# A change to a kernel

A Trainium2 kernel in raw Bass. Each change is traced through the code before it is run; then its result is given, and at the end why.

## The inputs

From the reference program:

~~~python
kernel_name = 'mk_perceiver_d1_seqx_r4_4e488f'
~~~

The reference program's inputs, by name, type and shape:

~~~text
x: float32 [64, 32, 256]
ctx_768: float32 [64, 257, 192]
mask_BxS_bf1: bool [64, 32]
mask_BxS2_bf1: bool [64, 257]
L0_xattn_Wq: float32 [256, 128]
L0_xattn_Wk: float32 [192, 128]
L0_xattn_Wv: float32 [192, 256]
L0_xattn_W_film_in: float32 [256, 512]
L0_xattn_b_film_in: float32 [512]
L0_xattn_W_film_out: float32 [256, 512]
L0_xattn_b_film_out: float32 [512]
L0_xattn_g_norm_in: float32 [256]
L0_xattn_b_norm_in: float32 [256]
L0_xattn_g_norm_out: float32 [256]
L0_xattn_b_norm_out: float32 [256]
L0_xattn_g_ffn: float32 [256]
L0_xattn_b_ffn: float32 [256]
L0_xattn_W1: float32 [256, 1024]
L0_xattn_b1: float32 [1024]
L0_xattn_W2: float32 [1024, 256]
L0_xattn_b2: float32 [256]
L0_xattn_log_dt: float32 [256]
L0_xattn_A_re: float32 [256, 64]
L0_xattn_A_im: float32 [256, 64]
L0_xattn_C_re: float32 [256, 64]
L0_xattn_C_im: float32 [256, 64]
L0_xattn_D_skip: float32 [256]
L0_xattn_mod_gate: float32 []
L0_attn_wq: float32 [256, 256]
L0_attn_wk: float32 [256, 256]
L0_attn_wv: float32 [256, 256]
L0_attn_wo: float32 [256, 256]
L0_ffn_w1: float32 [8, 256, 128]
L0_ffn_b1: float32 [8, 128]
L0_ffn_w2: float32 [8, 128, 256]
L0_ffn_b2: float32 [8, 256]
L0_ffn_centroids: float32 [8, 256]
L0_ffn_w_route: float32 [8, 256]
~~~

## The kernel

This version passes the check below. Parts that the changes do not touch are left out, as marked.

~~~python
from contextlib import ExitStack
import numpy as np
import concourse.bass as bass
from concourse import mybir
from concourse.alu_op_type import AluOpType as ALU
F32 = mybir.dt.float32
I32 = mybir.dt.int32
U8 = mybir.dt.uint8
ACT = mybir.ActivationFunctionType
AXX = mybir.AxisListType.X
ET = mybir.EngineType
NB, T, D = 64, 32, 256
G, DV = 257, 192
H, DH = 4, 32
TOPK, NS = 32, 64
HID, NE = 1024, 8
BT = 128 // T
# ... lines 18 to 35 left out
    def count(self, per, more):
        if self.static:
            v = per * (self.base + self.c) + more
            return v if v > 0 else None
        return self.base * per + (per * self.c + more)
    def half(self, per, more):
        if self.static:
            v = per * ((self.base + self.c) // 2) + more
            return v if v > 0 else None
        return self.base * (per // 2) + (per * (self.c // 2) + more)
def wait(eng, sem, value):
    if value is not None:
        eng.wait_ge(sem, value)
def wait_apart(eng, sem, value, passed):
    wait(eng, sem, value)
    if value is not None and not isinstance(value, int):
        eng.sem_inc(passed, 1)
def build(nc, d, out):
    with ExitStack() as ctx:
# ... lines 55 to 63 left out
        ident = sb("ident", [128, 128])
        sel = sb("sel", [128, T])
        block_mask = sb("block_mask", [128, BT, T])
        wq = sb("wq", [128, 2, 128])
        wk_pad = sb("wk_pad", [128, H, DV])
        film1 = sb("film1", [128, 4 * D])
        film2 = sb("film2", [65, 4 * D])
        w1 = sb("w1", [128, 2, HID])
# ... lines 72 to 75 left out
        gout = sb("gout", [128, D])
# ... lines 77 to 80 left out
        route = sb("route", [128, 2, 2 * NE])
        e_w1 = sb("e_w1", [128, 2, HID])
        e_w2 = expw[:, HID // 128:HID // 128 + NE, :]
        e_b1 = sb("e_b1", [128, NE])
# ... lines 85 to 91 left out
        ctx_n = [sb(f"ctx_n{i}", [128, BT, 2, DV]) for i in range(2)]
        ctx_l = [sb(f"ctx_l{i}", [128, DV]) for i in range(2)]
# ... lines 94 to 97 left out
        at = {"ang": 0}
# ... lines 99 to 111 left out
        qT = sb("qT", [128, 128])
        qk1 = sb("qk1", [128, BT, H, T])
        work = sb("work", [128, BT, G])
        expo = sb("expo", [128, BT, G])
        prob = sb("prob", [128, BT, G])
        am = sb("am", [128, G])
        qk2 = sb("qk2", [65, BT, H, T])
        top = sb("top", [128, BT, TOPK])
        nmax = sb("nmax", [128, BT])
        psum_row = sb("psum_row", [128, BT])
        rsum_row = sb("rsum_row", [128, BT])
        tm_tile = sb("tm_tile", [128, BT])
        wsel = sb("wsel", [128, BT, T])
        amT = sb("amT", [128, 2, 128])
        z = sb("z", [128, DV])
        zT1 = sb("zT1", [128, 128])
        zT2 = sb("zT2", [65, 128])
# ... lines 129 to 134 left out
        hT = over("ang", D)
        act1 = over("ang", HID // 128, 128)
        xt2 = over("ang", D)
        u_c = over("ang", D)
        xb_c = over("ang", D)
        x1 = over("ang", D)
        xl2 = over("ang", D)
# ... lines 142 to 145 left out
        x2 = [over("ang", D) for _ in range(2)]
        nmax_c = sb("nmax_c", [128, 1])
        p_c = sb("p_c", [128, T])
        sum_c = sb("sum_c", [128, 1])
        rsum_c = sb("rsum_c", [128, 1])
        pn_c = sb("pn_c", [128, T])
        pT_c = sb("pT_c", [128, T])
        pT_blk = sb("pT_blk", [128, BT, T])
        xl3 = over("ang", D)
        xT3 = over("ang", D)
        act2 = over("ang", NE, 128)
        acc = [over("ang", D) for _ in range(2)]
        dots = sb("dots", [128, 2 * NE])
        logit = sb("logit", [128, NE])
        best = sb("best", [128, NE])
        nbest = sb("nbest", [128, 1])
        e_d = sb("e_d", [128, NE])
        pg = sb("pg", [128, NE])
        sum_d = sb("sum_d", [128, 1])
        rsum_d = sb("rsum_d", [128, 1])
        gate = sb("gate", [128, NE])
        gateT = sb("gateT", [NE, 128])
        out_sb = [sb(f"out_sb{i}", [128, D]) for i in range(2)]
        bn = [sb(f"bn{i}", [128, 6]) for i in range(4)]
        mv = [sb(f"mv{i}", [128, 2]) for i in range(4)]
        var_in = [sb(f"var_in{i}", [128, 4]) for i in range(4)]
        rstd = [sb(f"rstd{i}", [128, 1]) for i in range(4)]
        nw_h = sb("nw_h", [128, 2 * NT])
        nw_t = sb("nw_t", [128, 2 * NT])
        inorm = sb("inorm", [128, 1])
# ... lines 176 to 211 left out
        S = [pb("S0"), pb("S1")]
        PA = pb("PA")
        B0, B1 = pb("B0"), pb("B1")
        C0 = pb("C0")
        D0, D1 = pb("D0"), pb("D1")
# ... lines 217 to 224 left out
        chains = {n: sem("self_" + n) for n in "tm g0 g1 g2 g3 len bn0 bn1 bn2 bn3 top taken u xhat xf logit best pg rsd yb rsc pn pT".split()}
        passed_v, passed_g = sem("passed_v"), sem("passed_g")
        ld_ctx = [sem("ld_ctx0"), sem("ld_ctx1")]
        st_out = [sem("st_out0"), sem("st_out1")]
# ... lines 229 to 242 left out
        def _(sp):
# ... lines 244 to 283 left out
            def step(a, b, c, dd):
                if a:
                    wait(sp, s["z_v"], a.count(1, -1))
                    at = ld_ctx[a.p]
# ... lines 288 to 316 left out
        def _(pool):
# ... lines 318 to 343 left out
            nc.gpsimd.memset(qk2[64:65, :, :, :], 1.0).then_inc(s["ones_set"], 1)
            nc.gpsimd.memset(zT2[64:65, :], 1.0).then_inc(s["ones_set"], 1)
# ... lines 346 to 355 left out
            def chain(ops, done, name, tile):
                ops = list(ops)
                links = len(ops) - 1
                for k, op in enumerate(ops):
                    ins = op()
                    if k < links:
                        ins.then_inc(chains[name], 1)
                        wait_apart(pool, chains[name], tile.count(links, k + 1), passed_g)
                    else:
                        ins.then_inc(s[done], 1)
            def norm(k, tile):
                wait_apart(pool, s[f"st{k}_v"], tile.count(1, 1), passed_g)
                w, h, y, t = (var_in[k][:, i:i + 1] for i in range(4))
                v = mv[k][:, 1:2]
                chain([lambda: nc.gpsimd.tensor_scalar(h, v, EPS, -0.5, ALU.add, ALU.mult),
                       lambda: nc.gpsimd.tensor_scalar(w, v, EPS, None, ALU.add),
                       *newton(w, h, rstd[k][:, 0:1], t)], f"rs{k}_g", f"g{k}", tile)
            def length(tile):
                w, h, y, t = (var_in[3][:, i:i + 1] for i in range(4))
                v = mv[3][:, 1:2]
                wait_apart(pool, s["rs3_g"], tile.count(1, 1), passed_g)
                chain([lambda: nc.gpsimd.tensor_scalar(h, v, -0.5, None, ALU.mult),
                       *newton(v, h, y, t),
# ... lines 379 to 407 stand in the diff
            run(ET.Pool, step)
        @block.scalar
        def _(act):
            A = nc.scalar.activation
            def copy(dst, src, done):
                A(dst, src, ACT.Copy).then_inc(s[done], 1)
            def gelus(dst, half, bank, bias, mm, done, tile):
                wait(act, s[mm], tile.count(1, 1))
                for k in range(4 * half, 4 * half + 4):
                    ins = A(dst[:, k, :], bank[:, 128 * (k % 4):128 * (k % 4) + 128], ACT.Gelu, bias=bias[:, k:k + 1])
                ins.then_inc(s[done], 1)
            def step(a, b, c, dd):
                one = lambda t: t.count(1, 1)
                def exps(q):
                    wait(act, s["prob_v"], a.count(4, 0))
                    for k in range(2):
                        wait(act, s["nmax_v"], a.count(2, q + 1))
                        wait(act, s["mr1_v"], a.count(4, 2 * q + k + 1))
                        A(expo[:, 2 * q + k, :], S[k][:, 0:G], ACT.Exp, bias=nmax[:, 2 * q + k:2 * q + k + 1], scale=SCALE).then_inc(s["exp_a"], 1)
# ... lines 427 to 465 stand in the diff
                if dd:
                    wait(act, s["gT_mm"], one(dd))
                    copy(gateT[:, :], D0[0:NE, 384:512], "gT_a")
                if b:
                    wait(act, s["hT_mm"], one(b))
# ... lines 471 to 487 stand in the diff
            for j, power in enumerate(WEXP):
                A(ang[:, j, :], s4a[:, 1, :], ACT.Copy, scale=float(power)).then_inc(s["setup_mul"], 1)
            act.wait_ge(s["setup_mul"], NPOW)
            A(ang[:, NPOW:NPOW + NP, :], ang[:, 0:NP, :], ACT.Identity, scale=1 / TWO_PI, bias=phase[:, 0:1])
            A(ang[:, NPOW + NP:2 * NPOW, :], ang[:, NP:NPOW, :], ACT.Identity, scale=1 / TWO_PI, bias=phase[:, 1:2]).then_inc(s["setup_turn"], 1)
            for j, power in enumerate(WEXP):
                ins = A(expw[:, j, :], s4a[:, 0, :], ACT.Exp, scale=float(power))
# ... lines 495 to 498 left out
            A(ang[:, NP:NPOW, :], ang[:, NP:NPOW, :], ACT.Sin, bias=phase[:, 3:4]).then_inc(s["setup_sin"], 1)
# ... lines 500 to 507 left out
        def _(dve):
# ... lines 509 to 515 left out
            for t in range(NT):
                V.bn_stats(bn_x[:, t % 2, :], x_all[:, t, :]).then_inc(s["bn_v"], 1)
# ... lines 518 to 535 left out
            def setup_late():
# ... lines 537 to 588 left out
                wide = lambda v, n: v.rearrange("p (o b) -> p o b", o=1).broadcast_to([128, n, D])
# ... lines 590 to 601 left out
                V.tensor_scalar(qk_w[:, :, :].rearrange("p a b -> p (a b)"), C0[:, :], 0.25, None, ALU.mult).then_inc(s["b1_sb"], 1)
# ... lines 603 to 605 left out
                dve.wait_ge(s["cent_t"], 1)
                V.tensor_copy(route[:, :, NE:2 * NE], S[1][:, 0:2 * NE].rearrange("p (a b) -> p a b", a=2)).then_inc(s["qkw_sb"], 1)
                dve.wait_ge(s["kf_sb"], 1)
            def stats(k, src, tile, done):
                V.bn_stats(bn[k][:, :], src).then_inc(chains[f"bn{k}"], 1)
                wait_apart(dve, chains[f"bn{k}"], tile.count(1, 1), passed_v)
                V.bn_aggr(mv[k][:, :], bn[k][:, :]).then_inc(s[done], 1)
# ... lines 613 to 630 stand in the diff
                        else:
                            wait_apart(dve, chains["taken"], a.count(12, 6 * q + 2 * (r8 - 2) + k + 1), passed_v)
                        V.max(top[:, 2 * q + k, 8 * r8:8 * r8 + 8], work[:, 2 * q + k, :]).then_inc(chains["top"], 1)
# ... lines 634 to 640 stand in the diff
                        wait(dve, s["exp_a"], a.count(4, 2 * q + k + 1))
                        V.scalar_tensor_tensor(prob[:, 2 * q + k, :], work[:, 2 * q + k, :], TAKEN, expo[:, 2 * q + k, :], ALU.is_equal, ALU.mult,
                                               accum_out=psum_row[:, 2 * q + k:2 * q + k + 1]).then_inc(s["prob_v"], 1)
# ... lines 644 to 775 stand in the diff
                    following = Tile(a.base, a.c + 1)
                step(a, b, c, dd, following)
            norm_input(Tile(0, 0))
            step_on(*tiles(0, 0))
            setup_late()
            run(ET.DVE, step_on)
        @block.tensor
        def _(pe):
            MM, TR = nc.tensor.matmul, nc.tensor.transpose
            def transposes(dst, src, done):
                for k in range(2):
                    ins = TR(dst[:, 128 * k:128 * k + 128], src[:, 128 * k:128 * k + 128], ident[:, :])
                ins.then_inc(s[done], 1)
            def step(a, b, c, dd):
                one = lambda t: t.count(1, 1)
                def scores(k):
                    wait(pe, s["qk_a"], one(a))
                    if k == 0:
                        pe_ctx = a.half(N_CTX, N_CTX)
                        wait(pe, ld_ctx[a.p], pe_ctx)
                    if k >= 2:
                        wait(pe, s["mr1_v"], a.count(4, k - 1))
                        wait(pe, s["exp_a"], a.count(4, k - 1))
# ... lines 799 to 842 stand in the diff
                    wait(pe, s["exp_a"], a.count(4, 0))
                    for h in range(H):
# ... lines 845 to 850 stand in the diff
                        for k in range(2):
                            ins = MM(C0[:, D + 128 * m:D + 128 * m + 128], qk_w[:, k, 128 * m:128 * m + 128], xT2[:, 128 * k:128 * k + 128], start=k == 0, stop=k == 1)
# ... lines 853 to 864 stand in the diff
                        rows = slice(T * k, T * k + T)
                        for m in range(2):
# ... lines 867 to 898 stand in the diff
                        for j in range(4):
                            vals = v_c[:, :].rearrange("p (j2 j t) -> p j2 j t", j2=2, j=4)[:, :, j, :]
                            o = C0[T * j:T * j + T, D + 64 * k:D + 64 * k + 64].rearrange("p (a t) -> p a t", a=2)
# ... lines 902 to 924 stand in the diff
                        if k == 4:
# ... lines 926 to 957 stand in the diff
            pe.wait_ge(s["ld_film"], LD_FILM)
            for rows, m, (f_in, f_out) in ((slice(0, 128), 128, (B0, B1)), (slice(128, 192), 64, (D0, D1))):
                for f, bank in enumerate((f_in, f_out)):
                    for k in range(2):
# ... lines 962 to 967 stand in the diff
            ins.then_inc(s["b1_mm"], 1)
            for m in range(2):
                for k in range(2):
                    ins = MM(C0[:, m * D:m * D + D], awq[:, k, 128 * m:128 * m + 128], awk[:, k, :], start=k == 0, stop=k == 1)
            ins.then_inc(s["qkw_mm"], 1)
            pe.wait_ge(s["cent_n"], 1)
            pe.wait_ge(s["b1_sb"], 1)
            for k in range(2):
                ins = TR(S[1][:, NE * k:NE * k + NE], cent[:, 128 * k:128 * k + 128], ident[0:NE, 0:NE])
# ... lines 977 to 981 left out
            MM(D1[0:T, 0:D], one0[:, :], dskip[:, :], start=False, stop=True).then_inc(s["kt_mm"], 1)
# ... lines 983 to 990 left out
def _constants():
# ... lines 992 to 994 left out
    C, S = np.cos(ph), -np.sin(ph)
    one, alt, nil = np.ones((1, T)), ((-1.0) ** np.arange(T))[None], np.zeros((1, T))
# ... lines 997 to 1000 left out
    half = np.repeat([0.0, 1.0], NS)
# ... lines 1002 to 1006 left out
    return {
        "ident": np.eye(128, dtype=f),
        "sel": np.tile(np.eye(T, dtype=f), (H, 1)),
# ... lines 1010 to 1061 left out
~~~

## The check

Each version is built for the chip and then run in the instruction-level simulator with its race detector on. The run must end, and the outputs must be finite and agree with the reference within bounds. A version can fail by a data race, a semaphore race, a deadlock, NaN or inf, wrong values, a read of memory that it has not written, or a refusal by the build. The simulator fills memory that was never written with NaN and refuses most reads of bytes that still belong to an earlier tile.

## Change 1, to the kernel above

~~~diff
--- before.py
+++ after.py
@@ -379,29 +379,31 @@
                        lambda: nc.gpsimd.tensor_scalar(t, rstd[3][:, 0:1], w, y, ALU.mult, ALU.mult),
                        lambda: nc.gpsimd.tensor_scalar(inorm[:, :], t, float(D) ** -0.5, 1e12, ALU.mult, ALU.min)], "inorm_g", "len", tile)
             def step(a, b, c, dd):
-                if a:
-                    wait_apart(pool, s["am_mm"], a.count(1, 0), passed_g)
+                def weights(t, q):
+                    wait_apart(pool, chains["tm"], t.count(1, 1), passed_g)
+                    wait_apart(pool, s["rsum_v"], t.count(2, q + 1), passed_g)
+                    wait_apart(pool, s["am_mm"], t.count(1, 0), passed_g)
+                    for k in (2 * q, 2 * q + 1):
+                        nc.gpsimd.tensor_scalar(wsel[:, k, :], sel[:, :], rsum_row[:, k:k + 1], tm_tile[:, k:k + 1], ALU.mult, ALU.mult).then_inc(s["wsel_g"], 1)
+                if b:
+                    weights(b, 1)
+                if a:
+                    wait_apart(pool, s["wsel_g"], a.count(4, 0), passed_g)
                     nc.gpsimd.tensor_copy(tm_tile[:, :], text_m[:, bass.ds(a.n * BT, BT)]).then_inc(chains["tm"], 1)
+                if c:
+                    norm(2, c)
                 if b:
                     wait_apart(pool, s["x1_v"], b.count(1, 0), passed_g)
                     nc.gpsimd.tensor_tensor(xb_c[:, :], x_all[:, b.n, :], bout[:, :], ALU.add).then_inc(s["xb_g"], 1)
                     norm(0, b)
                     nc.gpsimd.tensor_tensor(xt_b[:, :], xt[:, :], b2[:, :], ALU.add).then_inc(s["xtb_g"], 1)
-                def weights(q):
-                    wait_apart(pool, chains["tm"], a.count(1, 1), passed_g)
-                    wait_apart(pool, s["rsum_v"], a.count(2, q + 1), passed_g)
-                    for k in (2 * q, 2 * q + 1):
-                        nc.gpsimd.tensor_scalar(wsel[:, k, :], sel[:, :], rsum_row[:, k:k + 1], tm_tile[:, k:k + 1], ALU.mult, ALU.mult).then_inc(s["wsel_g"], 1)
-                if a:
-                    weights(0)
+                if a:
+                    weights(a, 0)
                 if c:
                     norm(3, c)
                     length(c)
-                if a:
-                    weights(1)
                 if b:
                     norm(1, b)
-                    norm(2, b)
             step(*tiles(0, 0))
             pool.wait_ge(s["kf_sb"], 1)
             pool.wait_ge(s["ld_w"], LD_W)
@@ -427,39 +429,51 @@
                 if a:
                     wait(act, s["xT_mm"], one(a))
                     copy(xT[:, :], PA[:, 0:D], "xT_a")
+                if dd:
+                    wait(act, s["xT3_mm"], one(dd))
+                    copy(xT3[:, :], D0[:, 0:D], "xT3_a")
+                if a:
+                    wait(act, s["qT_mm"], one(a))
+                    copy(qT[:, :], PA[:, D:D + 128], "qT_a")
+                if dd:
+                    wait(act, s["lg_mm"], one(dd))
+                    copy(dots[:, :], D0[:, D:D + 2 * NE], "dots_a")
+                if a:
+                    wait(act, s["qk_mm"], one(a))
+                    A(qk1[:, :, :, :].rearrange("p b h t -> p h b t"), S[0][:, :].rearrange("p (h b t) -> p h b t", h=H, b=BT), ACT.Copy)
+                    A(qk2[0:64, :, :, :].rearrange("p b h t -> p h b t"), S[1][0:64, :].rearrange("p (h b t) -> p h b t", h=H, b=BT), ACT.Copy).then_inc(s["qk_a"], 1)
+                if b:
+                    wait(act, s["am_mm"], one(b))
+                    copy(am[:, :], PA[:, 0:G], "am_a")
+                if dd:
+                    wait(act, s["nbest_v"], one(dd))
+                    A(e_d[:, :], logit[:, :], ACT.Exp, bias=nbest[:, :]).then_inc(s["ed_a"], 1)
+                if b:
+                    wait(act, s["amT_mm"], one(b))
+                    copy(amT[:, :, :].rearrange("p a b -> p (a b)"), PA[:, 0:256], "amT_a")
+                if a:
+                    exps(0)
+                if b:
+                    wait(act, s["zT_mm"], one(b))
+                    A(zT1[:, :], PA[:, 256:384], ACT.Copy)
+                    A(zT2[0:64, :], PA[0:64, 384:512], ACT.Copy).then_inc(s["zT_a"], 1)
                 if c:
                     wait(act, s["xT2_mm"], one(c))
                     copy(xT2[:, :], C0[:, 0:D], "xT2_a")
-                if a:
-                    wait(act, s["qT_mm"], one(a))
-                    copy(qT[:, :], PA[:, D:D + 128], "qT_a")
-                if c:
                     wait(act, s["v_mm"], one(c))
                     A(xmT[:, :], C0[:, D:2 * D], ACT.Copy)
                     copy(v_c[:, :], C0[:, 0:D], "v_a")
                 if a:
-                    wait(act, s["qk_mm"], one(a))
-                    A(qk1[:, :, :, :].rearrange("p b h t -> p h b t"), S[0][:, :].rearrange("p (h b t) -> p h b t", h=H, b=BT), ACT.Copy)
-                    A(qk2[0:64, :, :, :].rearrange("p b h t -> p h b t"), S[1][0:64, :].rearrange("p (h b t) -> p h b t", h=H, b=BT), ACT.Copy).then_inc(s["qk_a"], 1)
-                if dd:
-                    wait(act, s["xT3_mm"], one(dd))
-                    copy(xT3[:, :], D0[:, 0:D], "xT3_a")
+                    exps(1)
                 if c:
                     wait(act, s["nmaxc_v"], one(c))
                     A(p_c[:, :], C0[:, D:D + T], ACT.Exp, bias=nmax_c[:, :], accum_out=sum_c[:, :]).then_inc(s["pc_a"], 1)
-                if dd:
-                    wait(act, s["lg_mm"], one(dd))
-                    copy(dots[:, :], D0[:, D:D + 2 * NE], "dots_a")
-                if a:
-                    exps(0)
                 if b:
                     wait(act, s["inv_mm"], one(b))
                     copy(yb[:, :], B0[:, D:2 * D], "y_a")
                 if dd:
-                    wait(act, s["nbest_v"], one(dd))
-                    A(e_d[:, :], logit[:, :], ACT.Exp, bias=nbest[:, :]).then_inc(s["ed_a"], 1)
-                if a:
-                    exps(1)
+                    gelus(act2, 0, D1, e_b1, "e1a_mm", "g2a_a", dd)
+                    gelus(act2, 1, D0, e_b1, "e1b_mm", "g2b_a", dd)
                 if c:
                     wait(act, s["r_mm"], one(c))
                     A(r_c[:, :, :, :].rearrange("p j b t -> p b j t"), C0[:, D:2 * D].rearrange("p (b j t) -> p b j t", b=BT, j=2), ACT.Copy).then_inc(s["r_a"], 1)
@@ -471,17 +485,6 @@
                     copy(hT[:, :], B0[:, 0:D], "hT_a")
                     gelus(act1, 0, B1, b1, "w1a_mm", "ga_a", b)
                     gelus(act1, 1, B0, b1, "w1b_mm", "gb_a", b)
-                if dd:
-                    gelus(act2, 0, D1, e_b1, "e1a_mm", "g2a_a", dd)
-                    gelus(act2, 1, D0, e_b1, "e1b_mm", "g2b_a", dd)
-                if a:
-                    wait(act, s["am_mm"], one(a))
-                    copy(am[:, :], PA[:, 0:G], "am_a")
-                    wait(act, s["amT_mm"], one(a))
-                    copy(amT[:, :, :].rearrange("p a b -> p (a b)"), PA[:, 0:256], "amT_a")
-                    wait(act, s["zT_mm"], one(a))
-                    A(zT1[:, :], PA[:, 256:384], ACT.Copy)
-                    A(zT2[0:64, :], PA[0:64, 384:512], ACT.Copy).then_inc(s["zT_a"], 1)
             act.wait_ge(s["ld_s4"], LD_S4)
             A(logdt[:, :], logdt[:, :], ACT.Exp).then_inc(s["setup_dt"], 1)
             act.wait_ge(s["setup_ang"], 1)
@@ -613,18 +616,18 @@
             def norm_input(t):
                 V.tensor_scalar(xln[t.p][:, :], x_all[:, t.n, :], mean_x[:, t.n, 0:1], rs_x[:, 0, bass.ds(t.n, 1)], ALU.subtract, ALU.mult).then_inc(s["xln_v"], 1)
                 V.tensor_scalar(xhat[t.p][:, :], x_all[:, t.n, :], mean_x[:, t.n, 0:1], rs_x[:, 1, bass.ds(t.n, 1)], ALU.subtract, ALU.mult).then_inc(chains["xhat"], 1)
-            TOP_AT = ((0, 2, 6, 8), (4, 10, 12, 14))
+            TOP_AT = ((0, 2, 4, 8), (6, 10, 12, 14))
             def step(a, b, c, dd, following):
                 one = lambda t: t.count(1, 1)
-                def first(q):
+                def first(a, q):
                     for k in range(2):
                         wait_apart(dve, s["sc_mm"], a.count(4, 2 * q + k + 1), passed_v)
                         V.max(top[:, 2 * q + k, 0:8], S[k][:, 0:G]).then_inc(chains["top"], 1)
-                    wait(dve, chains["top"], a.count(16, 4 * q + 2))
+                    wait(dve, chains["top"], a.count(16, TOP_AT[q][0] + 2))
                     V.tensor_scalar(nmax[:, 2 * q:2 * q + 2], top[:, 2 * q:2 * q + 2, 0], -SCALE, None, ALU.mult).then_inc(s["nmax_v"], 1)
                     for k in range(2):
                         V.match_replace(work[:, 2 * q + k, :], top[:, 2 * q + k, 0:8], S[k][:, 0:G], TAKEN).then_inc(s["mr1_v"], 1)
-                def top8(q, r8):
+                def top8(a, q, r8):
                     for k in range(2):
                         if r8 == 1:
                             wait_apart(dve, s["mr1_v"], a.count(4, 2 * q + k + 1), passed_v)
@@ -634,7 +637,7 @@
                     for k in range(2):
                         wait_apart(dve, chains["top"], a.count(16, TOP_AT[q][r8] + k + 1), passed_v)
                         V.match_replace(work[:, 2 * q + k, :], top[:, 2 * q + k, 8 * r8:8 * r8 + 8], work[:, 2 * q + k, :], TAKEN).then_inc(chains["taken"], 1)
-                def probs(q):
+                def probs(a, q):
                     wait(dve, s["am_mm"], a.count(1, 0))
                     for k in range(2):
                         wait(dve, chains["taken"], a.count(12, 6 * q + 4 + k + 1))
@@ -644,132 +647,148 @@
                     wait(dve, s["prob_v"], a.count(4, 2 * q + 2))
                     wait(dve, s["wsel_g"], a.count(4, 2 * q - 2))
                     V.reciprocal(rsum_row[:, 2 * q:2 * q + 2], psum_row[:, 2 * q:2 * q + 2]).then_inc(s["rsum_v"], 1)
+                def gated(ks):
+                    for k in ks:
+                        bank = (D1, D0)[k // 2 % 2][:, k % 2 * D:k % 2 * D + D]
+                        wait(dve, s["eo_mm"], dd.count(NE + 1, min(k // 2 * 2 + 2, NE + 1)))
+                        if k == 0:
+                            wait(dve, s["gate_v"], one(dd))
+                            V.scalar_tensor_tensor(acc[0][:, :], bank, gate[:, 0:1], x2[dd.p][:, :], ALU.mult, ALU.add).then_inc(s["acc_v"], 1)
+                        elif k == 1:
+                            V.tensor_scalar(acc[1][:, :], bank, gate[:, 1:2], None, ALU.mult).then_inc(s["acc_v"], 1)
+                        else:
+                            wait(dve, s["acc_v"], dd.count(NE + 1, k - 1))
+                            if k < NE:
+                                V.scalar_tensor_tensor(acc[k % 2][:, :], bank, gate[:, k:k + 1], acc[k % 2][:, :], ALU.mult, ALU.add).then_inc(s["acc_v"], 1)
+                            else:
+                                V.tensor_tensor(acc[0][:, :], bank, acc[0][:, :], ALU.add).then_inc(s["acc_v"], 1)
+                if dd:
+                    wait(dve, s["rs3_g"], one(dd))
+                    V.tensor_scalar(xl3[:, :], x2[dd.p][:, :], mv[3][:, 0:1], rstd[3][:, 0:1], ALU.subtract, ALU.mult).then_inc(s["xl3_v"], 1)
+                if b:
+                    top8(b, 1, 3)
+                if c:
+                    wait(dve, s["rs1_g"], one(c))
+                    V.tensor_scalar(u_c[:, :], xt2[:, :], mv[1][:, 0:1], rstd[1][:, 0:1], ALU.subtract, ALU.mult).then_inc(chains["u"], 1)
+                if b:
+                    probs(b, 1)
+                if c:
+                    wait(dve, chains["u"], c.count(2, 1))
+                    V.tensor_tensor(u_c[:, :], u_c[:, :], gout[:, :], ALU.mult).then_inc(chains["u"], 1)
+                if dd:
+                    wait(dve, s["dots_a"], one(dd))
+                    wait(dve, s["inorm_g"], one(dd))
+                    V.scalar_tensor_tensor(logit[:, :], dots[:, NE:2 * NE], inorm[:, :], dots[:, 0:NE], ALU.mult, ALU.add).then_inc(chains["logit"], 1)
+                if c:
+                    wait(dve, chains["u"], c.count(2, 2))
+                    wait(dve, s["xb_g"], one(c))
+                    V.tensor_tensor(x1[:, :], u_c[:, :], xb_c[:, :], ALU.add).then_inc(s["x1_v"], 1)
+                if dd:
+                    wait_apart(dve, chains["logit"], one(dd), passed_v)
+                    V.max(best[:, :], logit[:, :]).then_inc(chains["best"], 1)
+                if c:
+                    wait_apart(dve, s["x1_v"], one(c), passed_v)
+                    V.bn_stats(bn[2][:, :], x1[:, :]).then_inc(chains["bn2"], 1)
+                if dd:
+                    wait(dve, chains["best"], one(dd))
+                    V.tensor_scalar(nbest[:, :], best[:, 0:1], -1.0, None, ALU.mult).then_inc(s["nbest_v"], 1)
+                if c:
+                    wait_apart(dve, chains["bn2"], one(c), passed_v)
+                    V.bn_aggr(mv[2][:, :], bn[2][:, :]).then_inc(s["st2_v"], 1)
+                if a:
+                    first(a, 0)
+                if dd:
+                    wait(dve, s["ed_a"], one(dd))
+                    V.scalar_tensor_tensor(pg[:, :], logit[:, :], best[:, 1:2], e_d[:, :], ALU.is_ge, ALU.mult, accum_out=sum_d[:, :]).then_inc(chains["pg"], 1)
+                if b:
+                    wait(dve, s["z_mm"], one(b))
+                    V.scalar_tensor_tensor(z[:, :], ctx_l[b.p][:, :], am[:, G - 1:G], PA[:, 0:DV], ALU.mult, ALU.add).then_inc(s["z_v"], 1)
+                if dd:
+                    wait(dve, chains["pg"], one(dd))
+                    V.reciprocal(rsum_d[:, :], sum_d[:, :]).then_inc(chains["rsd"], 1)
                 if c:
                     wait(dve, s["rs2_g"], one(c))
                     V.tensor_scalar(xl2[:, :], x1[:, :], mv[2][:, 0:1], rstd[2][:, 0:1], ALU.subtract, ALU.mult).then_inc(s["xl2_v"], 1)
                 if dd:
-                    wait(dve, s["rs3_g"], one(dd))
-                    V.tensor_scalar(xl3[:, :], x2[dd.p][:, :], mv[3][:, 0:1], rstd[3][:, 0:1], ALU.subtract, ALU.mult).then_inc(s["xl3_v"], 1)
+                    wait(dve, chains["rsd"], one(dd))
+                    V.tensor_scalar(gate[:, :], pg[:, :], rsum_d[:, :], None, ALU.mult).then_inc(s["gate_v"], 1)
+                if a:
+                    top8(a, 0, 1)
                 if b:
                     wait(dve, s["fin_mm"], one(b))
                     wait(dve, chains["xhat"], one(b))
                     V.tensor_tensor(xf[:, :], xhat[b.p][:, :], B0[:, 0:D], ALU.mult).then_inc(chains["xf"], 1)
                     wait(dve, chains["xf"], one(b))
                     V.tensor_tensor(xf[:, :], xf[:, :], B0[:, D:2 * D], ALU.add).then_inc(s["xf_v"], 1)
-                if c:
-                    wait(dve, s["s_mm"], one(c))
-                    V.reduce_max(nmax_c[:, :], C0[:, D:D + T], AXX, negate=True).then_inc(s["nmaxc_v"], 1)
+                if a:
+                    top8(a, 0, 2)
+                    first(a, 1)
                 if b:
                     wait(dve, s["fwd_mm"], one(b))
                     V.tensor_tensor(had[:, 0:2, :].rearrange("p a b -> p (a b)"), B1[:, :], kern_f[:, 0:2, :].rearrange("p a b -> p (a b)"), ALU.mult)
                     V.tensor_tensor(had[:, 2, :], B0[:, 0:D], kern_f[:, 2, :], ALU.mult).then_inc(s["had_v"], 1)
-                if a:
-                    first(0)
-                if dd:
-                    wait(dve, s["dots_a"], one(dd))
-                    wait(dve, s["inorm_g"], one(dd))
-                    V.scalar_tensor_tensor(logit[:, :], dots[:, NE:2 * NE], inorm[:, :], dots[:, 0:NE], ALU.mult, ALU.add).then_inc(chains["logit"], 1)
+                if c:
+                    wait(dve, s["s_mm"], one(c))
+                    V.reduce_max(nmax_c[:, :], C0[:, D:D + T], AXX, negate=True).then_inc(s["nmaxc_v"], 1)
+                if a:
+                    top8(a, 0, 3)
                 if c:
                     wait(dve, s["pc_a"], one(c))
                     V.reciprocal(rsum_c[:, :], sum_c[:, :]).then_inc(chains["rsc"], 1)
-                if dd:
-                    wait_apart(dve, chains["logit"], one(dd), passed_v)
-                    V.max(best[:, :], logit[:, :]).then_inc(chains["best"], 1)
-                if c:
-                    wait(dve, chains["rsc"], one(c))
-                    V.tensor_scalar(pn_c[:, :], p_c[:, :], rsum_c[:, :], None, ALU.mult).then_inc(chains["pn"], 1)
-                if dd:
-                    wait(dve, chains["best"], one(dd))
-                    V.tensor_scalar(nbest[:, :], best[:, 0:1], -1.0, None, ALU.mult).then_inc(s["nbest_v"], 1)
-                if c:
-                    wait_apart(dve, chains["pn"], one(c), passed_v)
-                    V.transpose(pT_c[:, :], pn_c[:, :]).then_inc(chains["pT"], 1)
-                if a:
-                    top8(0, 1)
-                if c:
-                    wait(dve, chains["pT"], one(c))
-                    V.tensor_tensor(pT_blk[:, :, :], pT_c[:, :].rearrange("p (o t) -> p o t", o=1).broadcast_to([128, BT, T]), block_mask[:, :, :], ALU.mult).then_inc(s["pt_v"], 1)
                 if b:
                     wait(dve, s["y_a"], one(b))
                     wait(dve, s["y_mm"], one(b))
                     V.tensor_tensor(yb[:, :], yb[:, :], B1[:, 0:D], ALU.mult).then_inc(chains["yb"], 1)
-                if dd:
-                    wait(dve, s["ed_a"], one(dd))
-                    V.scalar_tensor_tensor(pg[:, :], logit[:, :], best[:, 1:2], e_d[:, :], ALU.is_ge, ALU.mult, accum_out=sum_d[:, :]).then_inc(chains["pg"], 1)
+                if c:
+                    wait(dve, chains["rsc"], one(c))
+                    V.tensor_scalar(pn_c[:, :], p_c[:, :], rsum_c[:, :], None, ALU.mult).then_inc(chains["pn"], 1)
                 if b:
                     wait(dve, chains["yb"], b.count(2, 1))
                     V.tensor_tensor(yb[:, :], yb[:, :], B1[:, D:2 * D], ALU.add).then_inc(chains["yb"], 1)
-                if dd:
-                    wait(dve, chains["pg"], one(dd))
-                    V.reciprocal(rsum_d[:, :], sum_d[:, :]).then_inc(chains["rsd"], 1)
+                if c:
+                    wait_apart(dve, chains["pn"], one(c), passed_v)
+                    V.transpose(pT_c[:, :], pn_c[:, :]).then_inc(chains["pT"], 1)
                 if b:
                     wait(dve, chains["yb"], b.count(2, 2))
                     V.tensor_tensor(xt[:, :], yb[:, :], xln[b.p][:, :], ALU.add).then_inc(s["xt_v"], 1)
-                if dd:
-                    wait(dve, chains["rsd"], one(dd))
-                    V.tensor_scalar(gate[:, :], pg[:, :], rsum_d[:, :], None, ALU.mult).then_inc(s["gate_v"], 1)
-                if b:
-                    wait(dve, s["xt_v"], one(b))
+                if c:
+                    wait(dve, chains["pT"], one(c))
+                    V.tensor_tensor(pT_blk[:, :, :], pT_c[:, :].rearrange("p (o t) -> p o t", o=1).broadcast_to([128, BT, T]), block_mask[:, :, :], ALU.mult).then_inc(s["pt_v"], 1)
+                if b:
+                    wait_apart(dve, s["xt_v"], one(b), passed_v)
                     stats(0, xt[:, :], b, "st0_v")
                 if a:
-                    first(1)
-                    top8(0, 2)
+                    probs(a, 0)
+                    top8(a, 1, 1)
                 if c:
                     wait(dve, s["o2_mm"], one(c))
                     V.tensor_tensor(x2[c.p][:, :], x1[:, :], C0[:, 0:D], ALU.add).then_inc(s["x2_v"], 1)
                 if b:
                     wait(dve, s["rs0_g"], one(b))
                     V.tensor_scalar(hn[:, :], xt[:, :], mv[0][:, 0:1], rstd[0][:, 0:1], ALU.subtract, ALU.mult).then_inc(s["hn_v"], 1)
-                if c:
-                    wait(dve, s["x2_v"], one(c))
+                if dd:
+                    gated(range(0, 2))
+                if c:
+                    wait_apart(dve, s["x2_v"], one(c), passed_v)
                     stats(3, x2[c.p][:, :], c, "st3_v")
-                if a:
-                    top8(0, 3)
-                    probs(0)
-                    top8(1, 1)
-                    top8(1, 2)
-                    top8(1, 3)
-                    probs(1)
+                if dd:
+                    gated(range(2, 6))
+                if a:
+                    top8(a, 1, 2)
+                if dd:
+                    gated(range(6, NE + 1))
+                if following:
+                    norm_input(following)
+                if dd:
+                    wait(dve, s["acc_v"], dd.count(NE + 1, NE + 1))
+                    wait(dve, st_out[dd.p], dd.half(16, 0))
+                    V.tensor_tensor(out_sb[dd.p][:, :], acc[0][:, :], acc[1][:, :], ALU.add).then_inc(s["fin_v"], 1)
                 if b:
                     wait(dve, s["h2_mm"], one(b))
                     wait(dve, s["xtb_g"], one(b))
                     V.tensor_tensor(xt2[:, :], xt_b[:, :], B1[:, 0:D], ALU.add).then_inc(s["xt2_v"], 1)
-                    wait(dve, s["xt2_v"], one(b))
+                    wait_apart(dve, s["xt2_v"], one(b), passed_v)
                     stats(1, xt2[:, :], b, "st1_v")
-                def gated(ks):
-                    for k in ks:
-                        bank = (D1, D0)[k // 2 % 2][:, k % 2 * D:k % 2 * D + D]
-                        wait(dve, s["eo_mm"], dd.count(NE + 1, min(k // 2 * 2 + 2, NE + 1)))
-                        if k == 0:
-                            V.tensor_tensor(acc[0][:, :], x2[dd.p][:, :], bank, ALU.add).then_inc(s["acc_v"], 1)
-                        elif k == 1:
-                            V.tensor_scalar(acc[1][:, :], bank, gate[:, 0:1], None, ALU.mult).then_inc(s["acc_v"], 1)
-                        else:
-                            wait(dve, s["acc_v"], dd.count(NE + 1, k - 1))
-                            V.scalar_tensor_tensor(acc[k % 2][:, :], bank, gate[:, k - 1:k], acc[k % 2][:, :], ALU.mult, ALU.add).then_inc(s["acc_v"], 1)
-                if dd:
-                    gated(range(4))
-                if a:
-                    wait(dve, s["z_mm"], one(a))
-                    V.scalar_tensor_tensor(z[:, :], ctx_l[a.p][:, :], am[:, G - 1:G], PA[:, 0:DV], ALU.mult, ALU.add).then_inc(s["z_v"], 1)
-                if b:
-                    wait(dve, s["rs1_g"], one(b))
-                    V.tensor_scalar(u_c[:, :], xt2[:, :], mv[1][:, 0:1], rstd[1][:, 0:1], ALU.subtract, ALU.mult).then_inc(chains["u"], 1)
-                if following:
-                    norm_input(following)
-                if b:
-                    wait(dve, chains["u"], b.count(2, 1))
-                    V.tensor_tensor(u_c[:, :], u_c[:, :], gout[:, :], ALU.mult).then_inc(chains["u"], 1)
-                    wait(dve, chains["u"], b.count(2, 2))
-                    wait(dve, s["xb_g"], one(b))
-                    V.tensor_tensor(x1[:, :], u_c[:, :], xb_c[:, :], ALU.add).then_inc(s["x1_v"], 1)
-                    wait(dve, s["x1_v"], one(b))
-                    stats(2, x1[:, :], b, "st2_v")
-                if dd:
-                    gated(range(4, NE + 1))
-                    wait(dve, s["acc_v"], dd.count(NE + 1, NE + 1))
-                    wait(dve, st_out[dd.p], dd.half(16, 0))
-                    V.tensor_tensor(out_sb[dd.p][:, :], acc[0][:, :], acc[1][:, :], ALU.add).then_inc(s["fin_v"], 1)
             def step_on(a, b, c, dd):
                 following = None
                 if a and not (a.static and a.n == NT - 1):
@@ -799,44 +818,42 @@
                     bank = S[k % 2]
                     MM(bank[:, 0:G], qk1[:, k, :, :].rearrange("p h t -> p (h t)"), ctx_t1[a.p][:, k, :], start=True, stop=False)
                     MM(bank[:, 0:G], qk2[:, k, :, :].rearrange("p h t -> p (h t)"), ctx_t2[a.p][:, k, :], start=False, stop=True).then_inc(s["sc_mm"], 1)
-                def wide(halves, banks, w, xs, sems):
-                    for half in halves:
-                        for m in range(4):
-                            at = 128 * (4 * half + m)
-                            for k in range(2):
-                                ins = MM(banks[half][:, 128 * m:128 * m + 128], w[:, k, at:at + 128], xs[:, 128 * k:128 * k + 128], start=k == 0, stop=k == 1)
-                        ins.then_inc(s[sems[half]], 1)
+                def wide(half, bank, w, xs, done):
+                    for m in range(4):
+                        at = 128 * (4 * half + m)
+                        for k in range(2):
+                            ins = MM(bank[:, 128 * m:128 * m + 128], w[:, k, at:at + 128], xs[:, 128 * k:128 * k + 128], start=k == 0, stop=k == 1)
+                    ins.then_inc(s[done], 1)
                 def experts(ks):
                     for k in ks:
                         bank = (D1, D0)[k // 2 % 2][:, k % 2 * D:k % 2 * D + D]
-                        if k <= 1:
+                        if k == 0:
                             wait(pe, s["g2a_a"], one(dd))
                         elif k == 2:
-                            wait(pe, s["g2b_a"], one(dd))
+                            wait(pe, s["gT_a"], one(dd))
                         elif k >= 4 and k % 2 == 0:
                             wait(pe, s["acc_v"], dd.count(NE + 1, k - 2))
-                        if k == 0:
+                        if k == NE:
                             MM(bank, gateT[:, :], e_b2[:, :], start=True, stop=True).then_inc(s["eo_mm"], 1)
                         else:
-                            MM(bank, act2[:, k - 1, :], e_w2[:, k - 1, :], start=True, stop=True).then_inc(s["eo_mm"], 1)
-                if a:
-                    wait(pe, s["zT_a"], a.count(1, 0))
+                            MM(bank, act2[:, k, :], e_w2[:, k, :], start=True, stop=True).then_inc(s["eo_mm"], 1)
+                if a:
                     wait(pe, s["xln_v"], one(a))
                     transposes(PA, xln[a.p], "xT_mm")
-                if b:
-                    wait(pe, s["zT_a"], one(b))
-                    wait(pe, s["gb_a"], b.count(1, 0))
-                    MM(B0[:, :], zT1[:, :], film1[:, 0:512], start=True, stop=False)
-                    MM(B0[:, :], zT2[:, :], film2[:, 0:512], start=False, stop=True).then_inc(s["fin_mm"], 1)
+                if dd:
+                    wait(pe, s["xl3_v"], one(dd))
+                    wait(pe, s["acc_v"], dd.count(NE + 1, 0))
+                    transposes(D0, xl3, "xT3_mm")
                 if a:
                     wait(pe, s["xT_a"], one(a))
                     for k in range(2):
                         ins = MM(PA[:, D:D + 128], wq[:, k, :], xT[:, 128 * k:128 * k + 128], start=k == 0, stop=k == 1)
                     ins.then_inc(s["qT_mm"], 1)
-                if c:
-                    wait(pe, s["xl2_v"], one(c))
-                    wait(pe, s["x2_v"], c.count(1, 0))
-                    transposes(C0, xl2, "xT2_mm")
+                if dd:
+                    wait(pe, s["xT3_a"], one(dd))
+                    for k in range(2):
+                        ins = MM(D0[:, D:D + 2 * NE], xT3[:, 128 * k:128 * k + 128], route[:, k, :], start=k == 0, stop=k == 1)
+                    ins.then_inc(s["lg_mm"], 1)
                 if a:
                     wait(pe, s["qT_a"], one(a))
                     wait(pe, s["mr1_v"], a.count(4, 0))
@@ -845,6 +862,45 @@
                         MM(S[0][:, 128 * h:128 * h + 128], wk_pad[:, h, 0:128], qT[:, :], start=True, stop=True)
                         ins = MM(S[1][0:64, 128 * h:128 * h + 128], wk_pad[:, h, 128:DV], qT[:, :], start=True, stop=True)
                     ins.then_inc(s["qk_mm"], 1)
+                if dd:
+                    wait(pe, s["dots_a"], one(dd))
+                    wide(0, D1, e_w1, xT3, "e1a_mm")
+                if b:
+                    wait(pe, s["prob_v"], b.count(4, 4))
+                    wait(pe, s["wsel_g"], b.count(4, 4))
+                    for k in range(BT):
+                        ins = MM(PA[T * k:T * k + T, 0:G], wsel[:, k, :], prob[:, k, :], start=True, stop=True)
+                    ins.then_inc(s["am_mm"], 1)
+                if a:
+                    scores(0)
+                if b:
+                    wait(pe, s["am_a"], one(b))
+                    for k in range(2):
+                        ins = TR(PA[:, 128 * k:128 * k + 128], am[:, 128 * k:128 * k + 128], ident[:, :])
+                    ins.then_inc(s["amT_mm"], 1)
+                if a:
+                    scores(1)
+                if b:
+                    wait(pe, s["amT_a"], one(b))
+                    for k in range(BT):
+                        for m in range(2):
+                            ins = MM(PA[T * k:T * k + T, 0:DV], amT[:, m, T * k:T * k + T], ctx_n[b.p][:, k, m, :], start=m == 0, stop=m == 1)
+                    ins.then_inc(s["z_mm"], 1)
+                if dd:
+                    wide(1, D0, e_w1, xT3, "e1b_mm")
+                if b:
+                    wait(pe, s["z_v"], one(b))
+                    TR(PA[:, 256:384], z[:, 0:128], ident[:, :])
+                    TR(PA[0:64, 384:512], z[:, 128:DV], ident[:, :]).then_inc(s["zT_mm"], 1)
+                if c:
+                    wait(pe, s["xl2_v"], one(c))
+                    wait(pe, s["x2_v"], c.count(1, 0))
+                    transposes(C0, xl2, "xT2_mm")
+                if b:
+                    wait(pe, s["zT_a"], one(b))
+                    wait(pe, s["gb_a"], b.count(1, 0))
+                    MM(B0[:, :], zT1[:, :], film1[:, 0:512], start=True, stop=False)
+                    MM(B0[:, :], zT2[:, :], film2[:, 0:512], start=False, stop=True).then_inc(s["fin_mm"], 1)
                 if c:
                     wait(pe, s["xT2_a"], one(c))
                     for m in range(2):
@@ -853,12 +909,16 @@
                     for k in range(2):
                         ins = MM(C0[:, 0:D], xT2[:, 128 * k:128 * k + 128], wv_w[:, k, :], start=k == 0, stop=k == 1)
                     ins.then_inc(s["v_mm"], 1)
+                if a:
+                    scores(2)
                 if b:
                     wait(pe, s["xf_v"], one(b))
                     wait(pe, s["xt2_v"], b.count(1, 0))
                     for k, bank in enumerate((B1[:, 0:D], B1[:, D:2 * D], B0[:, 0:D])):
                         ins = MM(bank, dft_x[:, k, :], xf[:, :], start=True, stop=True)
                     ins.then_inc(s["fwd_mm"], 1)
+                if a:
+                    scores(3)
                 if c:
                     wait(pe, s["v_a"], one(c))
                     for k in range(BT):
@@ -867,32 +927,18 @@
                             cols = slice(128 * m + T * k, 128 * m + T * k + T)
                             ins = MM(C0[rows, D:D + T], xmT[:, cols], xT2[:, cols], start=m == 0, stop=m == 1)
                     ins.then_inc(s["s_mm"], 1)
-                if a:
-                    scores(0)
-                    scores(1)
-                if dd:
-                    wait(pe, s["xl3_v"], one(dd))
-                    wait(pe, s["acc_v"], dd.count(NE + 1, 0))
-                    transposes(D0, xl3, "xT3_mm")
                 if b:
                     wait(pe, s["had_v"], one(b))
                     for k in range(3):
                         ins = MM(B0[:, D:2 * D], dft_y[:, k, :], had[:, k, :], start=k == 0, stop=k == 2)
                     ins.then_inc(s["inv_mm"], 1)
-                if dd:
-                    wait(pe, s["xT3_a"], one(dd))
-                    for k in range(2):
-                        ins = MM(D0[:, D:D + 2 * NE], xT3[:, 128 * k:128 * k + 128], route[:, k, :], start=k == 0, stop=k == 1)
-                    ins.then_inc(s["lg_mm"], 1)
-                if b:
                     MM(B1[:, :], zT1[:, :], film1[:, 512:1024], start=True, stop=False)
                     MM(B1[:, :], zT2[:, :], film2[:, 512:1024], start=False, stop=True).then_inc(s["y_mm"], 1)
-                if a:
-                    scores(2)
-                    scores(3)
-                if dd:
-                    wait(pe, s["dots_a"], one(dd))
-                    wide((0,), (D1, D0), e_w1, xT3, ("e1a_mm", "e1b_mm"))
+                if dd:
+                    experts(range(0, 2))
+                    wait(pe, s["g2b_a"], one(dd))
+                    wait(pe, s["gate_v"], one(dd))
+                    TR(D0[0:NE, 384:512], gate[:, :], ident[:, :]).then_inc(s["gT_mm"], 1)
                 if c:
                     wait(pe, s["pt_v"], one(c))
                     for k in range(BT):
@@ -902,23 +948,27 @@
                             ins = MM(o, pT_blk[:, k, :], vals, start=True, stop=True)
                     ins.then_inc(s["r_mm"], 1)
                 if dd:
-                    wait(pe, s["gate_v"], one(dd))
-                    TR(D0[0:NE, 384:512], gate[:, :], ident[:, :]).then_inc(s["gT_mm"], 1)
+                    experts(range(2, 4))
                 if c:
                     wait(pe, s["r_a"], one(c))
                     for k in range(2):
                         ins = MM(C0[:, 0:D], r_c[:, k, :, :].rearrange("p b t -> p (b t)"), wo_w[:, k, :], start=k == 0, stop=k == 1)
                     ins.then_inc(s["o2_mm"], 1)
-                if dd:
-                    wait(pe, s["gT_a"], one(dd))
-                    wide((1,), (D1, D0), e_w1, xT3, ("e1a_mm", "e1b_mm"))
                 if b:
                     wait(pe, s["hn_v"], one(b))
+                    wait(pe, s["xt_v"], one(b))
                     transposes(B0, hn, "hT_mm")
+                if dd:
+                    experts(range(4, 6))
+                if b:
                     wait(pe, s["hT_a"], one(b))
-                    wide((0, 1), (B1, B0), w1, hT, ("w1a_mm", "w1b_mm"))
-                if dd:
-                    experts(range(0, 4))
+                    wide(0, B1, w1, hT, "w1a_mm")
+                if dd:
+                    experts(range(6, 8))
+                if b:
+                    wide(1, B0, w1, hT, "w1b_mm")
+                if dd:
+                    experts(range(8, NE + 1))
                 if b:
                     wait(pe, s["ga_a"], one(b))
                     for k in range(HID // 128):
@@ -926,32 +976,6 @@
                             wait(pe, s["gb_a"], one(b))
                         ins = MM(B1[:, 0:D], act1[:, k, :], w2[:, k, :], start=k == 0, stop=k == HID // 128 - 1)
                     ins.then_inc(s["h2_mm"], 1)
-                if a:
-                    wait(pe, s["prob_v"], a.count(4, 4))
-                    wait(pe, s["wsel_g"], a.count(4, 4))
-                    for k in range(BT):
-                        ins = MM(PA[T * k:T * k + T, 0:G], wsel[:, k, :], prob[:, k, :], start=True, stop=True)
-                    ins.then_inc(s["am_mm"], 1)
-                    wait(pe, s["am_a"], one(a))
-                    for k in range(2):
-                        ins = TR(PA[:, 128 * k:128 * k + 128], am[:, 128 * k:128 * k + 128], ident[:, :])
-                    ins.then_inc(s["amT_mm"], 1)
-                if dd:
-                    experts(range(4, 6))
-                if a:
-                    wait(pe, s["amT_a"], one(a))
-                    for k in range(BT):
-                        for m in range(2):
-                            ins = MM(PA[T * k:T * k + T, 0:DV], amT[:, m, T * k:T * k + T], ctx_n[a.p][:, k, m, :], start=m == 0, stop=m == 1)
-                    ins.then_inc(s["z_mm"], 1)
-                if dd:
-                    experts(range(6, 8))
-                if a:
-                    wait(pe, s["z_v"], one(a))
-                    TR(PA[:, 256:384], z[:, 0:128], ident[:, :])
-                    TR(PA[0:64, 384:512], z[:, 128:DV], ident[:, :]).then_inc(s["zT_mm"], 1)
-                if dd:
-                    experts(range(8, NE + 1))
             pe.wait_ge(s["ld_cent"], LD_CENT)
             pe.wait_ge(s["ones_set"], 2)
             step(*tiles(0, 0))
@@ -962,6 +986,8 @@
                         ins = MM(bank[0:m, :], wvT[:, k, rows], wff[:, k, f * 512:f * 512 + 512], start=k == 0, stop=k == 1)
             ins.then_inc(s["film_mm"], 1)
             pe.wait_ge(s["ld_w"], LD_W)
+            pe.wait_ge(s["mr1_v"], 4)
+            pe.wait_ge(s["exp_a"], 4)
             for m in range(HID // 128):
                 for k in range(2):
                     ins = MM(S[0][:, m:m + 1], w1[:, k, 128 * m:128 * m + 128], bffn[:, k:k + 1], start=k == 0, stop=k == 1)
~~~

### Trace

1. Hunks in order.
 - Pool: `weights` takes a tile. `weights(b, 1)` leads the step, then the `tm_tile` copy, then `norm(2, c)`. `weights(a, 0)` stays mid-step. The `am_mm` wait moves into `weights`.
 - ACT: am, amT and zT copies go from a to b; dd work moves earlier.
 - DVE: `TOP_AT` is renumbered. `top8(·,1,3)`, `probs(·,1)` and z go to b; u, x1 and stats 2 go to c. `gated` uses gate column k.
 - PE: am, amT and z go to b. Experts start at `act2[:, 0]` and the bias product is k = NE. The `zT_a` wait before the PA transposes goes.
 - PE setup: waits `mr1_v` 4 and `exp_a` 4 are added before S[0].

2. Does `TOP_AT` match the new issue order? For one tile DVE issues first(0), top8(0,1), top8(0,2), first(1), top8(0,3), top8(1,1), top8(1,2), and next step top8(1,3). Two `top` increments each give starts 0, 2, 4, 6, 8, 10, 12, 14. The tuple `((0, 2, 4, 8), (6, 10, 12, 14))` has the same numbers, and `first` waits `TOP_AT[q][0] + 2`, which is 2 and 8. `taken` runs (0,1..3), (1,1..3) in order, so `12, 6 * q + ...` still fits: top8(b,1,3) waits 9 and 10, and probs(b,1) waits 11 and 12. top8(b,1,3) precedes first(a,0), so no later tile's increment slips between.

3. Are the split halves' counters still monotone? `prob_v`, `rsum_v` and `wsel_g` get (b,0) in step b, then (b,1) at the head of step a, then (a,0). The PE wait `prob_v, b.count(4, 4)` therefore counts exactly b's four. `exps(0)` waits `prob_v, a.count(4, 0)`, met by probs(b,1), which runs before first(a,0) and protects expo.

4. Can prob, wsel, rsum_row or tm_tile be overwritten early? probs(a,0) waits `am_mm, a.count(1, 0)`, which is b's am. weights(a,0) has the same wait. `reciprocal` for q=0 waits `wsel_g` 4n−2, the first pair of the previous tile, which read those columns. The tm copy waits `wsel_g, a.count(4, 0)`, reached by weights(b,1) just before it. All four are held.

5. PA lost `wait(pe, s["zT_a"], a.count(1, 0))`. What orders xT(a) after the last zT readers? In the previous step PE waits `zT_a, one(b)` before fin, so that count is met before this step begins. At step 1 there was no earlier z, and tile 0's qT copy was waited as `qT_a`. Inside a step: am(b) writes PA after `qT_a`, amT after `am_a`, z after `amT_a`, zT after `z_v`. Each reader of the bank is waited before the next PE write.

6. Context slots: z now reads `ctx_n[b.p]` and `ctx_l[b.p]` a step later. SP waits `z_v, a.count(1, -1)`, tiles 0 to a−2, before reloading slot a.p. That slot's last reader is z of a−2, run in step a−1, so the count covers it. The load lines are left out; the wait's count fits a load of tile a.

7. D0 and D1. xT3 waits all 9 `acc_v` of the previous dd tile. e1a writes D1 after `dots_a`, e1b writes D0 after the same wait. Experts 0,1 write D1 after `g2a_a`. `g2b_a` and `gate_v` precede the gate transpose into D0, and k=2 waits `gT_a`. k=4 (D1) waits acc 2, k=6 (D0) acc 4, k=8 (D1) acc 6. `gated` waits eo 2, 4, 6, 8, 9, always a full pair, so DVE reads one bank while PE fills the other. `act2[:, 4..7]` lies behind `g2b_a`. Column `gate[:, k:k+1]` pairs with `e_w2[:, k]`; k=0 adds x2 and k=8 adds the gated bias: the same sum, re-ordered. The k=0 operation has one PSUM tensor input, which is legal.

8. B0, B1 and C0. fin waits `gb_a` of c; fwd waits `xf_v` and xt2 of c, the last B1 reader. inv and y follow `had_v`. hT follows `hn_v`, hence y_a and both yb reads. w1a and w1b follow `hT_a`; h2 follows `ga_a`, then `gb_a`. C0: xT2 waits x2 of the previous tile, s waits `v_a`, r waits `pt_v` (after p_c), o2 waits `r_a`. The skill's bank-collision rule is met by these waits.

9. Deadlock? The queues are followed for a full step.
 - DVE xl3 lets PE transpose; ACT xT3, then dots, release logit and nbest. probs(b,1) needs last step's exps; Pool weights(b,1) then releases PE am.
 - PE scores(0) needs `qk_a`, which ACT does before am. amT needs `am_a`, before e_d on ACT. Scores(1) releases first(a,0).
 - ACT e_d needs nbest, ahead of first on DVE; then amT, and PE z. DVE z follows pg (`ed_a`), so zT and fin proceed. xl2 needs norm(2,c), reached by Pool early.
 - scores(2) needs exp 1; scores(3) sits after fwd, which needs xf, and xf precedes first(a,1). ACT v copy precedes exps(1) and p_c, and s follows scores(3).

10. The rest of that chain: had, inv, y copy; then act2 gelus, experts 0,1, gate transpose, r (`pt_v` precedes gated(0) on DVE). ACT copies r, then gT; experts 2,3; o2; x2. hn needs norm(0,b), whose st0 is earlier. gated 4,5 need hT on PE, already released by hn. gated 6,7 need w1a, whose `hT_a` follows gT on ACT. Experts 8 need acc 6, issued before. No cycle appears.

11. Stage moves b to c: `xb_g, one(c)` was produced last step, and the new xb(b) waits `x1_v, b.count(1, 0)`, c's x1. `rs1_g` of c comes from last step's norm(1,b). xt2 is rewritten only at the step's end, after DVE has waited on its chain `u` for u(c), which read it. rstd[1] is rewritten after `st1_v`, later than that read. xt_b is rewritten after norm(0,b) passes st0, behind the previous xt2 read. inorm waits st3 of c, later than logit(dd).

12. Setup: after step 0 PE no longer waits through am, so S[0] and S[1] could still be in use. The added `mr1_v` 4 and `exp_a` 4 cover all four slices, and DVE and ACT finish these within step 0. Tail steps without a run b, c and dd parts independently with static counts. Parts of setup and `run` are left out.

13. Riskiest new access: PE writing PA for xT(a) without its wait; closed by `wait(pe, s["zT_a"], one(b))` before fin in the preceding step. No open fault remains, so the forecast is a pass, with doubt left for the unprinted setup lines.

Verdict before the run: it passes the check (chance of passing: 87 in 100).

### Result

The version passed the check.

## Why change 1 passed

A near version failed with a data race:

~~~text
PsumBankConflict: PSUM bank conflict (core 0): PE WRITE(S0) and the earlier DVE READ(S0) both use PSUM bank 0, partitions 0-31, and nothing orders them: the earlier instruction is DVE instruction #59 and engine PE is only synchronized with DVE instructions through #50.
Prior Instruction I-1826 : DVE Max wait:S[sc_mm]>=3 out=[dt.float32@top_set+64:[[128, 128], [1, 8]]] in=[dt.float32@S0_set:[[512, 128], [1, 257]]]  update:S[self_top]++1
[cut]
~~~

From that version to this one:

~~~diff
--- before.py
+++ after.py
@@ -389,4 +389,5 @@
                     weights(b, 1)
                 if a:
+                    wait_apart(pool, s["wsel_g"], a.count(4, 0), passed_g)
                     nc.gpsimd.tensor_copy(tm_tile[:, :], text_m[:, bass.ds(a.n * BT, BT)]).then_inc(chains["tm"], 1)
                 if c:
@@ -652,4 +653,5 @@
                         wait(dve, s["eo_mm"], dd.count(NE + 1, min(k // 2 * 2 + 2, NE + 1)))
                         if k == 0:
+                            wait(dve, s["gate_v"], one(dd))
                             V.scalar_tensor_tensor(acc[0][:, :], bank, gate[:, 0:1], x2[dd.p][:, :], ALU.mult, ALU.add).then_inc(s["acc_v"], 1)
                         elif k == 1:
@@ -985,4 +987,6 @@
             ins.then_inc(s["film_mm"], 1)
             pe.wait_ge(s["ld_w"], LD_W)
+            pe.wait_ge(s["mr1_v"], 4)
+            pe.wait_ge(s["exp_a"], 4)
             for m in range(HID // 128):
                 for k in range(2):
~~~

The tightest place is the setup after step 0. PE's last step-0 scores are slices 2 and 3, and `scores(3)` waits only for `mr1_v` 2 and `exp_a` 2. In the kernel before the change, PE still ran `wait(pe, s["prob_v"], a.count(4, 4))` for `a` in that step. Each `prob_v` follows its `exp_a`, so all S readers were done before the setup matmul `MM(S[0][:, m:m+1], w1[...` began. The change moves that block to `b`, which is absent in step 0.

The near version lacked `pe.wait_ge(s["mr1_v"], 4)` and `pe.wait_ge(s["exp_a"], 4)`. Its message names PE WRITE(S0) against a DVE Max that waits `sc_mm` >= 3 and writes `top_set+64`. That is `first(a, 1)` with k = 0: 2·1 + 0 + 1 = 3, and slice 2 times 32 is 64. The message cuts off the PE instruction; the setup matmul is likely, since `qk` of the next step waits for `mr1_v` itself.

`mr1_v` 4 comes from the fourth match_replace that reads S, after every Max that reads S; `exp_a` 4 covers ACT's four Exp reads. The rule is the message's: nothing ordered two engines on one PSUM bank. The Trainium skill also forbids such access on one bank and quadrant.

On a chip. No chip run of this version is shown, and a pass in the simulator leaves that open.

The trace in hindsight. The forecast was right. Step 12 decided it: it saw that PE "no longer waits through am" and that the two added waits cover all four slices, which is the fault in the near version's message.

Step 13 ranked PA as the riskiest access instead; its reason holds, but the near version broke at S0.

Step 7 says "always a full pair"; `gated` waits for 2, 4, 6, 8 and 9, so the fifth group is one product, k = 8. This is harmless.

The other counts recount correctly, among them `TOP_AT` starts 0 to 14, `taken` 9 to 12 and `acc_v` 2, 4, 6.

Step 6 rested partly on left-out load lines, and step 12 on unprinted parts of setup and `run`; the pass settles both for the simulator.

To carry over. When a block moves to a later pipeline stage, list the waits it carried in the first step, and check that code running right after that step, such as setup reusing the same PSUM banks, still waits for every reader on each engine.
